# A change to a kernel

A Trainium2 kernel in raw Bass. Each change is traced through the code before it is run; then its result is given, and at the end why.

## The inputs

From the reference program:

~~~python
kernel_name = 'mk_conv_seq_d4_conv_nhwc768_r2_ee526c'
~~~

The reference program's inputs, by name, type and shape:

~~~text
x: float32 [2, 64, 64, 384]
L0_conv_w1: float32 [2, 8, 48, 48]
L0_conv_b1: float32 [2, 8, 48]
L0_conv_w2: float32 [2, 8, 48, 48]
L0_conv_b2: float32 [2, 8, 48]
L1_conv_ln1_g: float32 [384]
L1_conv_ln1_b: float32 [384]
L1_conv_ln2_g: float32 [384]
L1_conv_ln2_b: float32 [384]
L1_conv_w1: float32 [2, 8, 48, 48]
L1_conv_b1: float32 [2, 8, 48]
L1_conv_w2: float32 [2, 8, 48, 48]
L1_conv_b2: float32 [2, 8, 48]
L1_conv_mlp_w1: float32 [384, 1536]
L1_conv_mlp_b1: float32 [1536]
L1_conv_mlp_w2: float32 [1536, 384]
L1_conv_mlp_b2: float32 [384]
L2_conv_w1r: float32 [48, 48]
L2_conv_w1i: float32 [48, 48]
L2_conv_b1: float32 [48, 2]
L2_conv_w2r: float32 [48, 48]
L2_conv_w2i: float32 [48, 48]
L2_conv_b2: float32 [48, 2]
L3_conv_w1: float32 [8, 48, 48, 2]
L3_conv_b1: float32 [8, 48, 2]
L3_conv_w2: float32 [8, 48, 48, 2]
L3_conv_b2: float32 [8, 48, 2]
~~~

## The kernel

This version passes the check below. Parts that the changes do not touch are left out, as marked.

~~~python
from contextlib import ExitStack
import concourse.bass as bass
from concourse import mybir
ALU = mybir.AluOpType
ACT = mybir.ActivationFunctionType
F32 = mybir.dt.float32
F32R = mybir.dt.float32r
P = 128
BATCH, SIDE, CHANNELS = 2, 64, 384
BLOCKS, BLOCK = 8, 48
PAIR = 2 * BLOCK
PAIRS = CHANNELS // PAIR
ROWPAIRS = SIDE * SIDE // P
CHUNK = 4
CHUNKS = ROWPAIRS // CHUNK
HALF = SIDE // 2
HIDDEN = 4 * CHANNELS
KC, HC = CHANNELS // P, HIDDEN // P
TOKENS = 4 * P
TILES = BATCH * SIDE * SIDE // TOKENS
LAG = 2
WPART = 2 * CHANNELS
# ... lines 23 to 25 left out
ONE_GELU = 8.0
LN_EPS = 1e-5
(C_D1, C_ID, C_D2, C_D2A, C_D2B, C_D5, C_D6) = [P * n for n in range(7)]
C_D5P, C_D5P0, C_SIGN = 7 * P, 9 * P, 11 * P
C_COLS = C_SIGN + 5
ROWS = PAIR + 1
SECOND, BIAS = ROWS, ROWS + PAIR
# ... lines 33 to 38 stand in the diff
POST_BESIDE = (((), (1, 2)), ((3,), (4,)), ((5,), (6,)), ((7,), (8, 9)))
F1_BESIDE = ((0,), (1,), (2, 3), (4, 5), (6, 7))
class Layer:
    def __init__(self, index, kh, forward, inverse, act, shrink, norm, chain_base):
        self.index, self.kh = index, kh
        self.forward, self.inverse = forward, inverse
        self.act, self.shrink, self.norm = act, shrink, norm
        if kh == SIDE:
            self.groups = [(0, 1, 1, [(0, SIDE, C_D2A, [0]), (SIDE, SIDE, C_D2B, [0])],
                            [(0, 0, C_D5, SIDE, 0, True, True), (1, 0, C_D5, SIDE, SIDE, True, True)])]
            for s in range(1, HALF, 4):
                n = min(4, HALF - s)
                self.groups.append((s, n, 2, [(0, SIDE, C_D2, [0, 2]), (SIDE, SIDE, C_D2, [1, min(3, n - 1)])],
                                    [(j % 2, j // 2, C_D5, P, j * P, True, True) for j in range(n)]))
        else:
            self.groups = []
            for s in range(0, HALF, 4):
                rows = [(j * HALF, HALF, C_D2A if s + j == 0 else C_D2, [j]) for j in range(4)]
                items = [(j, 0, C_D5P0 if s + j == 0 else C_D5P, 2 * P, 2 * j * P, True, True) for j in range(2)]
                self.groups.append((s, 4, 1, rows, items))
# ... lines 59 to 64 stand in the diff
        body(i, False)
    body(count - 1, True)
def first_of(i):
    return isinstance(i, int) and i == 0
def wait_past(engine, semaphore, value):
    if not isinstance(value, int) or value > 0:
        engine.wait_ge(semaphore, value)
def make_layers():
    layers, base = [], 0
    for index, (kh, fwd, inv, act, shrink, norm) in enumerate([
            (SIDE, 1.0, 1.0 / (SIDE * SIDE), ACT.Relu, True, False),
            (HALF, 1.0 / SIDE, 1.0 / SIDE, ACT.Gelu, False, True),
            (SIDE, 1.0 / SIDE, 1.0 / SIDE, ACT.Relu, True, False),
# ... lines 78 to 83 stand in the diff
    with ExitStack() as ctx:
        def sb(name, shape):
            return ctx.enter_context(nc.sbuf_tensor(name, shape, F32))
        def sbr(name, shape):
            return ctx.enter_context(nc.sbuf_tensor(name, shape, F32R))
        def sem(name):
            return ctx.enter_context(nc.semaphore(name))
        after = [nc.dram_tensor(f"after_{n}", (BATCH, SIDE * SIDE, CHANNELS), F32).ap() for n in range(4)]
        layer_in = [x, after[0], after[2], after[3]]
        layer_out = [after[0], after[1], after[3], out]
        UNIT = ROWPAIRS * PAIR
        const = sb("const", [P, C_COLS])
# ... lines 96 to 110 stand in the diff
        w2h, w2l = sbr("w2h", [P, KC * HIDDEN]), sbr("w2l", [P, KC * HIDDEN])
        with ExitStack() as scope:
            def sb(name, shape, dtype=F32):
                return scope.enter_context(nc.sbuf_tensor(name, shape, dtype))
            with nc.sbuf_tensor("wraw", [P, WPART], F32) as wraw, \
                    nc.sbuf_tensor("st", [P, BATCH * ROWPAIRS, PAIRS, 6], F32) as st:
                pass
            sb("early", [P, 2 * 4 * CHANNELS])
            xs1 = sb("xs1", [P, UNIT])
            res = sb("res", [P, 2, UNIT])
# ... lines 121 to 127 stand in the diff
            v = sb("v", [P, SIDE, 2, HALF])
# ... lines 129 to 134 stand in the diff
                return scope.enter_context(nc.sbuf_tensor(name, shape, dtype))
            xm = sb("xm", [P, 2, 4, CHANNELS])
            g = sb("g", [P, 2, TOKENS])
            gl = sb("gl", [P, 4, TOKENS], F32R)
            xh = sb("xh", [P, 2, 4, CHANNELS])
            om = sb("om", [P, 2, 4, CHANNELS])
# ... lines 141 to 146 stand in the diff
        F6_BANKS = (M2_BANK, F5_BANK)
        TURN_BANKS, MM1_BANKS, MM2_BANKS = (6, 7), (4, 5), (0, 1, 2, 3)
        s_const, s_wts = sem("s_const"), sem("s_wts")
        basis_high, basis_low = sem("basis_high"), sem("basis_low")
        x_loaded = [[sem(f"x_loaded{b}{part}") for part in range(HALVES)] for b in range(BATCH)]
        stored = [[sem(f"stored{b}{part}") for part in range(HALVES)] for b in range(BATCH)]
        w_loaded, w_ready = sem("w_loaded"), sem("w_ready")
# ... lines 154 to 159 stand in the diff
        gcol_ready, shifted = sem("gcol_ready"), sem("shifted")
        centred, gained, ln_step, sum_ready = sem("centred"), sem("gained"), sem("ln_step"), sem("sum_ready")
        st_done, mv_ready, rs_step, rstd_ready = sem("st_done"), sem("mv_ready"), sem("rs_step"), sem("rstd_ready")
        wpart_loaded, wpart_high, wpart_low = sem("wpart_loaded"), sem("wpart_high"), sem("wpart_low")
        m_loaded = [sem("m_loaded0"), sem("m_loaded1")]
        m_stored = [sem("m_stored0"), sem("m_stored1")]
        st2_done, mv2_ready, rs2_step, rstd2_ready = sem("st2_done"), sem("mv2_ready"), sem("rs2_step"), sem("rstd2_ready")
        xh_ready, skip_ready = sem("xh_ready"), sem("skip_ready")
        turned, mt_ready, mt_high, mt_low = sem("turned"), sem("mt_ready"), sem("mt_high"), sem("mt_low")
        mm1_done, g_ready, g_high, g_low = sem("mm1_done"), sem("g_ready"), sem("g_high"), sem("g_low")
        mm2_done, om_ready = sem("mm2_done"), sem("om_ready")
        def basis(col, width=P):
            return const[:, col:col + width]
# ... lines 173 to 180 left out
        def half_view(a, b, i, part):
            n = ROWPAIRS // HALVES
# ... lines 183 to 190 left out
        def _(sp):
            sp.dma_start(const[:, :], consts).then_inc(s_const, 16)
            def load_weights(L, i):
                sp.dma_start(wstage[0:ROWS, :, :],
                             spectral[L.index].rearrange("(g k) p n -> p g k n", k=2)[:, bass.ds(i, 1)]
                             .rearrange("p o k n -> p (o k) n")).then_inc(w_loaded, 16)
            def load_half(L, b, i, part):
                sp.dma_start(half_buffer(xs[b], part),
                             half_view(layer_in[L.index], b, i, part)).then_inc(x_loaded[b][part], 16)
            def spectral_layer(L, loaded, following):
                if not loaded:
                    for part in range(HALVES):
                        load_half(L, 0, 0, part)
                    load_weights(L, 0)
                    for part in range(HALVES):
                        load_half(L, 1, 0, part)
                if L.index == 0:
# ... lines 208 to 214 stand in the diff
                            for part in range(HALVES):
                                sp.wait_ge(stored[0][part], 16 * PAIRS * (L.index + 1))
                            for r in range(2):
                                sp.dma_start(xm[:, r], tile_view(after[1], r)).then_inc(m_loaded[r], 16)
                        for part in range(HALVES):
                            sp.wait_ge(res_ready, CHUNKS * (L.units + b) + HALF_CHUNKS * (part + 1) + i * (2 * CHUNKS))
                            sp.dma_start(half_view(layer_out[L.index], b, i, part),
# ... lines 222 to 224 left out
                            elif following:
                                sp.wait_ge(stored[b][part], 16 * (PAIRS * L.index + 1))
                                load_half(following, b, 0, part)
                iterate(sp, PAIRS, body)
            def split_loads():
                for n in range(2 * WPARTS):
                    if n:
                        sp.wait_ge(wpart_low, n)
                    m = n % WPARTS
                    if n < WPARTS:
                        src = w1[m // 2 * P:(m // 2 + 1) * P, m % 2 * WPART:(m % 2 + 1) * WPART]
                    else:
                        src = w2[2 * m * P:2 * (m + 1) * P, :].rearrange("(k p) n -> p k n", p=P)
                    dst = wraw[:, :] if n < WPARTS else wraw[:, :].rearrange("p (k n) -> p k n", k=2)
                    sp.dma_start(dst, src).then_inc(wpart_loaded, 16)
# ... lines 240 to 250 stand in the diff
                            for n in range(2):
                                sp.wait_ge(m_stored[n], 16 * TILES // (2 * BATCH))
                            for part in range(HALVES):
                                load_half(layers[2], 0, 0, part)
                            load_weights(layers[2], 0)
                        sp.wait_ge(om_ready, 4 * (r + 1) + i * 8)
                        sp.dma_start(tile_view(after[2], 2 * i + r), om[:, r]).then_inc(m_stored[r], 16)
                        if not last:
                            sp.dma_start(xm[:, r], tile_view(after[1], 2 * i + (2 + r))).then_inc(m_loaded[r], 16)
                iterate(sp, TILES // 2, body)
                for r in range(2):
                    sp.wait_ge(m_stored[r], 16 * TILES // 2)
                for part in range(HALVES):
                    load_half(layers[2], 1, 0, part)
            spectral_layer(layers[0], False, layers[1])
            spectral_layer(layers[1], True, None)
            token_mlp_moves()
            spectral_layer(layers[2], True, layers[3])
            spectral_layer(layers[3], True, None)
            for b in range(BATCH):
                for part in range(HALVES):
                    sp.wait_ge(stored[b][part], 16 * PAIRS * 4)
        @block.tensor
        def _(pe):
            pe.wait_ge(s_const, 16)
            pe.wait_ge(basis_low, 1)
            def f1(L, b, i, k):
                if L.norm:
                    pe.wait_ge(centred, CHUNKS * b + k + 1 + i * (2 * CHUNKS))
                    src = res[:, b]
                else:
                    if k % HALF_CHUNKS == 0:
                        pe.wait_ge(x_loaded[b][k // HALF_CHUNKS], 16 * (PAIRS * L.index + 1) + i * 16)
                    src = xs[b]
                if k >= 2:
                    pe.wait_ge(y_ready, CHUNKS * (L.units + b) + k - 1 + i * (2 * CHUNKS))
                for j in range(CHUNK):
                    r = CHUNK * k + j
                    mm = pe.matmul(ps[0:PAIR, F1_BANKS[k % 2], j * P:(j + 1) * P],
                                   src[:, r * PAIR:(r + 1) * PAIR], basis(C_D1), start=True, stop=True)
                mm.then_inc(f1_done, 1)
            def post(L, b, i, t, beside):
# ... lines 293 to 298 left out
                if k >= 0:
# ... lines 300 to 302 left out
                    for m, (d, data) in enumerate([(d6h, vth), (d6h, vtl), (d6l, vth)]):
                        mm = pe.matmul(ps[:, F6_BANKS[k % 2], 0:CHUNK * PAIR], d[:, :], data[:, k % 2, :],
                                       start=m == 0, stop=m == 2)
                    mm.then_inc(f6_done, 1)
                if t < CHUNKS:
                    for j in range(CHUNK):
                        r = 2 * (CHUNK * t + j)
                        mm = pe.transpose(ps[:, TT_BANKS[t % 2], j * PAIR:(j + 1) * PAIR],
                                          v[0:PAIR, r:r + 2].rearrange("p a b c -> p (a b c)"),
                                          ident[0:PAIR, 0:PAIR])
                    mm.then_inc(tt_done, 1)
            def turn(r, i, k):
# ... lines 315 to 318 left out
                for j in range(4):
                    mm = pe.transpose(ps[:, TURN_BANKS[k % 2], j * P:(j + 1) * P],
                                      xh[:, r, j, k * P:(k + 1) * P], ident)
                mm.then_inc(turned, 1)
            def chain(L, b, i, before, after):
                done = L.chain + b * L.n
                step = 2 * L.n
# ... lines 326 to 328 left out
                for t in range(L.n + STAGES - 1):
                    k = t - 5
                    if 0 <= k < L.n:
                        pe.wait_ge(u_ready, done + k + 1 + i * step)
                        if k == 0 and before:
                            pe.wait_ge(res_ready, before_done + before[2] * (2 * CHUNKS))
                        if k >= 1:
                            pe.wait_ge(v_ready, done + k + i * step)
                        for half, pos, col, width, to, first, final in L.groups[k][4]:
                            mm = pe.matmul(ps[0:PAIR, F5_BANK, to:to + width],
                                           u[:, k % 2, half, pos * PAIR:(pos + 1) * PAIR],
                                           basis(col, width), start=first, stop=final)
                        mm.then_inc(f5_done, 1)
                    k = t - 4
                    if 0 <= k < L.n:
                        pe.wait_ge(h_ready, 2 * (done + k + 1) + i * (2 * step))
                        if k == 0 and before:
                            pe.wait_ge(res_ready, before_done - 1 + before[2] * (2 * CHUNKS))
                        npos = L.groups[k][2]
                        to = ps[:, M2_BANK, 0:npos * 2 * PAIR].rearrange("p (a q n c) -> p a q n c", a=2, q=npos, n=2)
                        for pos in range(npos):
                            for n in range(2):
                                mm = pe.matmul(to[:, :, pos, n], h[0:ROWS, k % 2, n, pos * P:(pos + 1) * P],
                                               w[0:ROWS, n, SECOND:BIAS].rearrange("p (a c) -> p a c", a=2),
                                               start=True, stop=True)
# ... lines 354 to 366 stand in the diff
                        pe.wait_ge(zs_ready, done + k + 1 + i * step)
                        for pos in range(L.groups[k][2]):
                            for n in range(2):
                                at, to = (2 * pos + n) * PAIR, (2 * n + pos) * P
                                mm = pe.transpose(ps[0:PAIR, T2_BANK, to:to + P], zs[:, k % 2, at:at + PAIR], ident)
                        mm.then_inc(t2_done, 1)
                    k = t - 1
                    if 0 <= k < L.n:
                        pe.wait_ge(z_ready, done + k + 1 + i * step)
                        npos = L.groups[k][2]
                        to = ps[:, F2_BANK, 0:npos * 2 * PAIR].rearrange("p (q n a c) -> p q n a c", q=npos, n=2, a=2)
                        src = z[:, k % 2, :].rearrange("p (s n c) -> p s n c", n=2, c=BLOCK)
                        for ri in range(2):
                            for p0, rows, col, slots in L.groups[k][3]:
                                stop = slots[-1] + 1
                                by = slots[1] - slots[0] if len(slots) > 1 else 1
                                mm = pe.matmul(to[p0:p0 + rows, :, :, ri], basis(col + ri * SIDE, rows),
                                               src[:, slots[0]:stop:by], start=True, stop=True)
                        mm.then_inc(f2_done, 1)
# ... lines 386 to 389 left out
                    if k < L.n:
# ... lines 391 to 395 left out
                        s0, slots = L.groups[k][0:2]
                        for j in range(slots):
                            mm = pe.transpose(ps[:, T_BANK, j * PAIR:(j + 1) * PAIR],
                                              y[0:PAIR, s0 + j].rearrange("p a b -> p (a b)"),
                                              ident[0:PAIR, 0:PAIR])
                        mm.then_inc(t_done, 1)
# ... lines 402 to 409 left out
            def spectral_layer(L, previous, following):
                if not previous:
                    for k in range(CHUNKS):
                        f1(L, 0, 0, k)
                    if L.index > 0:
                        pe.wait_ge(om_ready, 4 * TILES)
                def body(i, last):
                    before = (previous, 1, PAIRS - 1) if first_of(i) else (L, 1, i - 1)
# ... lines 418 to 420 left out
                iterate(pe, PAIRS, body)
                if not following:
                    for t in range(POST_STEPS):
                        post(L, 1, PAIRS - 1, t, False)
            def token_mlp():
                def first(r, i, n):
# ... lines 427 to 430 left out
                    for k in range(KC):
                        at = slice(k * HIDDEN + n * P, k * HIDDEN + (n + 1) * P)
                        for m, (a, b) in enumerate([(w1h, mth), (w1h, mtl), (w1l, mth)]):
                            mm = pe.matmul(ps[:, MM1_BANKS[n % 2], :], a[:, at], b[:, r, k, :],
                                           start=k == 0 and m == 0, stop=k == KC - 1 and m == 2)
                    mm.then_inc(mm1_done, 1)
                def second(r, i, n):
# ... lines 438 to 440 left out
                    at = slice(n * CHANNELS, (n + 1) * CHANNELS)
                    for j in range(4):
                        part = slice(j * P, (j + 1) * P)
                        for m, (a, b) in enumerate([(gh, w2h), (gh, w2l), (gl, w2h)]):
                            mm = pe.matmul(ps[:, MM2_BANKS[j], 0:CHANNELS], a[:, n % 4, part], b[:, at],
                                           start=n == 0 and m == 0, stop=n == HC - 1 and m == 2)
                        if n == HC - 1:
                            mm.then_inc(mm2_done, 1)
# ... lines 449 to 459 left out
                pe.wait_ge(res_ready, CHUNKS * layers[2].units)
                iterate(pe, TILES // 2, body)
            spectral_layer(layers[0], None, layers[1])
            spectral_layer(layers[1], layers[0], None)
            token_mlp()
            spectral_layer(layers[2], None, layers[3])
            spectral_layer(layers[3], layers[2], None)
        @block.scalar
        def _(act):
            def f1(L, b, i, k):
                act.wait_ge(f1_done, CHUNKS * (L.units + b) + k + 1 + i * (2 * CHUNKS))
                r = 2 * CHUNK * k
                to = y[0:PAIR].rearrange("p k a r -> p r a k")[:, r:r + 2 * CHUNK]
                src = ps[0:PAIR, F1_BANKS[k % 2], :].rearrange("p (r a k) -> p r a k", a=2, k=HALF)
                if not L.norm:
                    act.activation(to, src, ACT.Copy).then_inc(y_ready, 1)
# ... lines 476 to 478 left out
                act.activation(to, src, ACT.Identity, scale=gcol[0:PAIR, 0:1]).then_inc(y_ready, 1)
# ... lines 480 to 483 left out
            def post(L, b, i, t):
                if t < CHUNKS:
                    act.wait_ge(tt_done, CHUNKS * (L.units + b) + t + 1 + i * (2 * CHUNKS))
                    act.activation(vth[:, t % 2, :], ps[:, TT_BANKS[t % 2], 0:CHUNK * PAIR],
                                   ACT.Copy).then_inc(vt_high, 1)
            def turn(r, i, k):
                act.wait_ge(turned, KC * r + k + 1 + i * (2 * KC))
                act.activation(mt[:, k, :], ps[:, TURN_BANKS[k % 2], :], ACT.Identity,
                               scale=colp[:, HC + k:HC + k + 1],
                               bias=colp[:, HC + KC + k:HC + KC + k + 1]).then_inc(mt_ready, 1)
            def chain(L, b, i, before, after):
                done = L.chain + b * L.n
                step = 2 * L.n
                if before:
                    post(*before, 0)
                for t in range(L.n + STAGES - 1):
                    k = t - 5
                    if 0 <= k < L.n:
                        act.wait_ge(f5_done, done + k + 1 + i * step)
                        s0, slots = L.groups[k][0:2]
                        act.activation(v[0:PAIR].rearrange("p r a k -> p k a r")[:, s0:s0 + slots],
                                       ps[0:PAIR, F5_BANK, 0:slots * P].rearrange("p (k a r) -> p k a r", a=2, r=SIDE),
                                       ACT.Copy, scale=L.inverse).then_inc(v_ready, 1)
                    k = t - 3
                    if 0 <= k < L.n:
                        act.wait_ge(m1_done, done + k + 1 + i * step)
                        width = L.groups[k][2] * P
                        for n in range(2):
                            act.activation(h[0:ROWS, k % 2, n, 0:width],
                                           ps[0:ROWS, M1_BANK, n * 2 * P:n * 2 * P + width],
                                           L.act, bias=w[0:ROWS, n, BIAS:W_COLS]).then_inc(h_ready, 1)
                    k = t - 2
# ... lines 516 to 522 stand in the diff
                        for p in POST_BESIDE[t][0]:
                            post(*before, p)
                    k = t
                    if k < L.n:
                        act.wait_ge(t_done, done + k + 1 + i * step)
                        n = L.groups[k][1] * PAIR
                        act.activation(z[:, k % 2, 0:n], ps[:, T_BANK, 0:n], ACT.Copy).then_inc(z_ready, 1)
                    if before and t < len(POST_BESIDE):
                        for p in POST_BESIDE[t][1]:
                            post(*before, p)
                    if after and t >= L.n:
                        for p in F1_BESIDE[t - L.n]:
# ... lines 535 to 541 stand in the diff
                        act.activation(wpart(w1h, w2h, t - SPLIT_AT), wraw[:, :], ACT.Copy).then_inc(wpart_high, 1)
            def spectral_layer(L, previous, following):
                if not previous:
                    for k in range(CHUNKS):
                        f1(L, 0, 0, k)
                def body(i, last):
                    before = (previous, 1, PAIRS - 1) if first_of(i) else (L, 1, i - 1)
                    after = (L, 0, i + 1) if not last else (following, 0, 0)
                    chain(L, 0, i, before if before[0] else None, (L, 1, i))
                    chain(L, 1, i, (L, 0, i), after if after[0] else None)
                iterate(act, PAIRS, body)
                if not following:
                    for t in range(POST_STEPS):
                        post(L, 1, PAIRS - 1, t)
            def token_mlp():
                def first(r, i, n):
                    act.wait_ge(mm1_done, HC * r + n + 1 + i * (2 * HC))
                    wait_past(act, g_low, HC * r + n - 1 + i * (2 * HC))
                    act.activation(g[:, n % 2, :], ps[:, MM1_BANKS[n % 2], :], ACT.Gelu,
# ... lines 561 to 571 left out
                act.wait_ge(res_ready, CHUNKS * layers[2].units)
                iterate(act, TILES // 2, body)
            spectral_layer(layers[0], None, layers[1])
            spectral_layer(layers[1], layers[0], None)
            token_mlp()
            spectral_layer(layers[2], None, layers[3])
            spectral_layer(layers[3], layers[2], None)
        @block.vector
        def _(dve):
            dve.wait_ge(s_const, 16)
            dve.tensor_copy(d6h[:, :], basis(C_D6)).then_inc(basis_high, 1)
            dve.wait_ge(basis_high, 1)
            dve.tensor_tensor(d6l[:, :], basis(C_D6), d6h[:, :], ALU.subtract).then_inc(basis_low, 1)
            def chain(L, b, i, before, extra):
# ... lines 586 to 592 stand in the diff
                    k = t - 4
                    if 0 <= k < L.n:
                        dve.wait_ge(m2_done, done + k + 1 + i * step)
                        n = L.groups[k][2] * PAIR
                        if L.shrink:
                            dve.tensor_scalar(clamp[:, 0:2 * n], ps[:, M2_BANK, 0:2 * n], LAMBDA, -LAMBDA,
                                              ALU.min, ALU.max).then_inc(clamped, 1)
                            dve.wait_ge(clamped, shrunk + k + 1 + i * step)
                        for half in range(2):
                            rows = slice(half * SIDE, (half + 1) * SIDE)
                            for ri in range(2):
                                at = slice(ri * n, (ri + 1) * n)
                                to = u[ri * SIDE:(ri + 1) * SIDE, k % 2, half, 0:n]
                                if L.shrink:
                                    ins = dve.tensor_tensor(to, ps[rows, M2_BANK, at], clamp[rows, at], ALU.subtract)
# ... lines 608 to 613 stand in the diff
                        n = L.groups[k][2] * 2 * PAIR
                        dve.tensor_scalar(zs[:, k % 2, 0:n], ps[:, F2_BANK, 0:n],
                                          L.forward, None, ALU.mult).then_inc(zs_ready, 1)
                    if before and t < len(POST_BESIDE):
                        for p in POST_BESIDE[t][0] + POST_BESIDE[t][1]:
                            post(*before, p)
                    if before and before[0].index == 0:
# ... lines 621 to 625 left out
            def split(n):
                dve.wait_ge(wpart_high, n + 1)
                dve.tensor_tensor(wpart(w1l, w2l, n), wraw[:, :], wpart(w1h, w2h, n),
                                  ALU.subtract).then_inc(wpart_low, 1)
            def aggregate(b, part):
                n = ROWPAIRS // HALVES
                dve.wait_ge(st_done, (2 * PAIRS - 1 + b) * ROWPAIRS)
                for r in range(b * ROWPAIRS + part * n, b * ROWPAIRS + (part + 1) * n):
                    dve.bn_aggr(mv[:, r, :], st[:, r].rearrange("p a b -> p (a b)")).then_inc(mv_ready, 1)
            def centre(b, i, k):
                if k % HALF_CHUNKS == 0:
                    part = k // HALF_CHUNKS
                    dve.wait_ge(x_loaded[b][part], 16 * (PAIRS + 1) + i * 16)
                    dve.wait_ge(stored[b][part], 16 * PAIRS + i * 16)
                if k == 0:
                    if first_of(i):
                        dve.wait_ge(mv_ready, (b + 1) * ROWPAIRS)
                        dve.wait_ge(rstd_ready, b + 1)
                for r in range(k * CHUNK, (k + 1) * CHUNK):
                    at, row = slice(r * PAIR, (r + 1) * PAIR), b * ROWPAIRS + r
                    ins = dve.tensor_scalar(res[:, b, at], xs[b][:, at], mv[:, row, 0:1], rstd[:, row:row + 1],
                                            ALU.subtract, ALU.mult)
                ins.then_inc(centred, 1)
            def post(L, b, i, t):
                base = CHUNKS * (L.units + b)
                k = t - POST_SKEW
                if k == 0:
                    if L.norm:
                        dve.wait_ge(sum_ready, b + 1 + i * 2)
                    else:
                        for part in range(HALVES):
                            dve.wait_ge(x_loaded[b][part], 16 * (PAIRS * L.index + 1) + i * 16)
                    if not L.norm and not (L.index == 0 and first_of(i)):
                        for part in range(HALVES):
                            dve.wait_ge(stored[b][part], 16 * PAIRS * L.index + i * 16)
                if k >= 0:
                    dve.wait_ge(f6_done, base + k + 1 + i * (2 * CHUNKS))
                    at = slice(k * CHUNK * PAIR, (k + 1) * CHUNK * PAIR)
                    dve.tensor_tensor(res[:, b, at], ps[:, F6_BANKS[k % 2], 0:CHUNK * PAIR], xs[b][:, at],
                                      ALU.add).then_inc(res_ready, 1)
                if t < CHUNKS:
                    dve.wait_ge(vt_high, base + t + 1 + i * (2 * CHUNKS))
                    dve.tensor_tensor(vtl[:, t % 2, :], ps[:, TT_BANKS[t % 2], 0:CHUNK * PAIR], vth[:, t % 2, :],
                                      ALU.subtract).then_inc(vt_low, 1)
            def unit_statistics(b, i, k):
                dve.wait_ge(res_ready, CHUNKS * b + k + 1 + i * (2 * CHUNKS))
                for r in range(k * CHUNK, (k + 1) * CHUNK):
                    dve.bn_stats(st[:, b * ROWPAIRS + r, i if isinstance(i, int) else bass.ds(i, 1), :],
                                 res[:, b, r * PAIR:(r + 1) * PAIR]).then_inc(st_done, 1)
# ... lines 675 to 685 stand in the diff
                for j in range(4):
                    dve.tensor_scalar(xh[:, r, j, :], xm[:, r, j, :], mv2[:, r, j, 0:1], rstd2[:, r, j:j + 1],
                                      ALU.subtract, ALU.mult).then_inc(xh_ready, 1)
            def split_input(r, i, k):
                dve.wait_ge(mt_ready, KC * r + k + 1 + i * (2 * KC))
                dve.tensor_copy(mth[:, r, k, :], mt[:, k, :]).then_inc(mt_high, 1)
                dve.wait_ge(mt_high, KC * r + k + 1 + i * (2 * KC))
                dve.tensor_tensor(mtl[:, r, k, :], mt[:, k, :], mth[:, r, k, :],
                                  ALU.subtract).then_inc(mt_low, 1)
            def spectral_layer(L, previous, following):
# ... lines 696 to 698 left out
                def body(i, last):
                    first, second = {}, {}
                    if L.index == 0 and first_of(i):
                        first = {SPLIT_AT + t: [lambda t=t: split(t)] for t in range(2 * WPARTS)}
# ... lines 703 to 710 left out
                    if L.index == 0 and last:
                        second = centre_steps(0, 0)
                        second.update({4 + part: [lambda part=part: aggregate(0, part)] for part in range(HALVES)})
                    before = (previous, 1, PAIRS - 1) if first_of(i) else (L, 1, i - 1)
                    chain(L, 0, i, before if before[0] else None, first)
                    chain(L, 1, i, (L, 0, i), second)
                iterate(dve, PAIRS, body)
                if not following:
                    for t in range(POST_STEPS):
                        post(L, 1, PAIRS - 1, t)
                        if L.norm and t < KC:
                            split_input(0, 0, t)
            def token_mlp():
                def split_hidden(r, i, n):
                    dve.wait_ge(g_high, HC * r + n + 1 + i * (2 * HC))
                    dve.tensor_tensor(gl[:, n % 4, :], g[:, n % 2, :], gh[:, n % 4, :],
                                      ALU.subtract).then_inc(g_low, 1)
                def results(r, i):
                    if r == 0 and first_of(i):
                        for part in range(HALVES):
                            dve.wait_ge(stored[1][part], 16 * PAIRS * 2)
                    dve.wait_ge(skip_ready, r + 1 + i * 2)
                    wait_past(dve, m_stored[r], i * 16)
                    for j in range(4):
                        dve.wait_ge(mm2_done, 4 * r + j + 1 + i * 8)
                        dve.tensor_tensor(om[:, r, j, :], ps[:, MM2_BANKS[j], 0:CHANNELS], xm[:, r, j, :],
                                          ALU.add).then_inc(om_ready, 1)
# ... lines 738 to 752 left out
            spectral_layer(layers[0], None, layers[1])
            spectral_layer(layers[1], layers[0], None)
            token_mlp()
            spectral_layer(layers[2], None, layers[3])
            spectral_layer(layers[3], layers[2], None)
        @block.gpsimd
        def _(pool):
            pool.memset(power[:, :], -0.5).then_inc(rs_step, 1)
            pool.memset(eps[:, :], LN_EPS).then_inc(rs_step, 1)
            pool.wait_ge(s_const, 16)
            def weights(L, i):
                pool.wait_ge(w_loaded, 16 * (PAIRS * L.index + 1) + i * 16)
                wait_past(pool, m2_done, L.chain + i * (2 * L.n))
                real = C_SIGN + (1 if L.act == ACT.Gelu else 0)
                imag = SECOND + BLOCK
                src, to = wstage[0:ROWS], w[0:ROWS]
                pool.tensor_tensor(to[:, :, 0:BLOCK], src[:, :, 0:BLOCK],
                                   const[0:ROWS, C_SIGN:C_SIGN + 1].unsqueeze(1).to_broadcast([ROWS, 2, BLOCK]),
                                   ALU.mult).then_inc(w_ready, 1)
                pool.tensor_copy(to[:, :, BLOCK:ROWS], src[:, :, BLOCK:ROWS]).then_inc(w_ready, 1)
                pool.tensor_scalar(to[:, :, SECOND:imag], src[:, :, SECOND:imag], const[0:ROWS, real:real + 1], None,
                                   ALU.mult).then_inc(w_ready, 1)
                if L.act == ACT.Gelu:
                    pool.tensor_scalar(to[:, :, imag:BIAS], src[:, :, imag:BIAS],
                                       const[0:ROWS, C_SIGN + 2:C_SIGN + 3], None, ALU.mult).then_inc(w_ready, 1)
# ... lines 778 to 783 stand in the diff
                pool.tensor_tensor(gcol[0:PAIR, :], lncol[0:PAIR, bass.ds(i, 1), :].rearrange("p o a -> p (o a)"),
                                   const[0:PAIR, C_SIGN + 3:C_SIGN + 5], ALU.mult).then_inc(gcol_ready, 1)
            def gain(b, i):
                rv = res[:, b, :].rearrange("p (r c) -> p r c", c=PAIR)
                gain = lnrow[:, 0:1, bass.ds(i * PAIR, PAIR)].to_broadcast([P, ROWPAIRS, PAIR])
                pool.wait_ge(f1_done, CHUNKS * (layers[1].units + b + 1) + i * (2 * CHUNKS))
                pool.tensor_tensor(rv, rv, gain, ALU.mult).then_inc(gained, 1)
            def residual(b, i):
                xv = xs[b][:, :].rearrange("p (r c) -> p r c", c=PAIR)
                rv = res[:, b, :].rearrange("p (r c) -> p r c", c=PAIR)
                shift = lnrow[:, 1:2, bass.ds(i * PAIR, PAIR)].to_broadcast([P, ROWPAIRS, PAIR])
                pool.wait_ge(gained, b + 1 + i * 2)
                pool.tensor_tensor(xv, xv, rv, ALU.add).then_inc(ln_step, 1)
                pool.wait_ge(ln_step, b + 1 + i * 2)
                pool.tensor_tensor(xv, xv, shift, ALU.add).then_inc(sum_ready, 1)
            def spectral_layer(L, previous, following):
                def body(i, last):
                    if L.norm:
                        gain(1, i)
                        residual(1, i)
                    if not last:
                        if L.norm:
                            norm_columns(i + 1)
                        weights(L, i + 1)
                        if L.norm:
                            gain(0, i + 1)
# ... lines 810 to 816 stand in the diff
                        if following.norm:
                            gain(0, 0)
                            root(1)
                            residual(0, 0)
                if not previous:
                    weights(L, 0)
                iterate(pool, PAIRS, body)
# ... lines 824 to 841 stand in the diff
            spectral_layer(layers[0], None, layers[1])
            spectral_layer(layers[1], layers[0], None)
            token_mlp()
            spectral_layer(layers[2], None, layers[3])
            spectral_layer(layers[3], layers[2], None)
def host_constants():
    import numpy as np
    n, f = np.arange(SIDE), 2 * np.pi / SIDE
# ... lines 850 to 852 left out
    d1 = np.kron(np.eye(2), col.reshape(SIDE, SIDE))
    inv = 2 * col.transpose(1, 2, 0)
    inv[:, 0] /= 2
    d6 = np.kron(np.eye(2), inv.reshape(SIDE, SIDE))
    c, s = np.cos(f * np.outer(n, n)), np.sin(f * np.outer(n, n))
    o = np.zeros((SIDE, SIDE))
# ... lines 859 to 862 left out
    def pair(first):
        m = np.zeros((2, 2, HALF, 2, 2 * SIDE))
        for slot, d in enumerate((first, d5)):
            m[:, slot, :, slot, :] = d.reshape(2, SIDE, 2 * SIDE)[:, :HALF]
        return m.reshape(P, 4 * SIDE)
    sign = np.ones((P, 5))
    sign[BLOCK:PAIR, 0:2] = -1
    sign[ONE_ROW, 1:3] = 1 / ONE_GELU
    sign[:, 4] = SIDE
    return np.concatenate([d1, np.eye(P), d2, d2a, d2b, d5, d6, pair(d5), pair(d5a), sign],
                          1).astype(np.float32)
def pack_spectral(w1, b1, w2, b2, one):
    import numpy as np
    t = np.zeros((BLOCKS, ROWS, W_COLS), np.float32)
    for row in range(2):
        rows = slice(row * BLOCK, (row + 1) * BLOCK)
        for to in range(2):
            t[:, rows, to * BLOCK:(to + 1) * BLOCK] = w1[row ^ to]
            t[:, rows, SECOND + to * BLOCK:SECOND + (to + 1) * BLOCK] = w2[row ^ to]
        t[:, ONE_ROW, SECOND + row * BLOCK:SECOND + (row + 1) * BLOCK] = b2[row]
# ... lines 883 to 885 left out
def kernel(**inputs):
# ... lines 887 to 901 left out
    arrays = {
        "x": a["x"].reshape(BATCH, SIDE * SIDE, CHANNELS),
# ... lines 904 to 906 left out
        "lncol": np.stack([a["L1_conv_ln1_g"], a["L1_conv_ln1_b"]], 1).reshape(PAIRS, PAIR, 2).transpose(1, 0, 2),
# ... lines 908 to 911 left out
        "b2": a["L1_conv_mlp_b2"],
# ... lines 913 to 916 left out
    out = nc.dram_tensor("out", (BATCH, SIDE * SIDE, CHANNELS), F32, kind="ExternalOutput").ap()
    build(nc, *args, out)
    r = run_bass_kernel_spmd(nc, [arrays], core_ids=[0])
    return np.asarray(r.results[0]["out"]).reshape(BATCH, SIDE, SIDE, CHANNELS)
~~~

## The check

Each version is built for the chip and then run in the instruction-level simulator with its race detector on. The run must end, and the outputs must be finite and agree with the reference within bounds. A version can fail by a data race, a semaphore race, a deadlock, NaN or inf, wrong values, a read of memory that it has not written, or a refusal by the build. The simulator fills memory that was never written with NaN and refuses most reads of bytes that still belong to an earlier tile.

## Change 1, to the kernel above

~~~diff
--- before.py
+++ after.py
@@ -33,6 +33,7 @@
 W_COLS = BIAS + 1
 HALVES = 2
 HALF_CHUNKS = CHUNKS // HALVES
+W_STEPS = 8
 STAGES = 6
 POST_SKEW = 2
 POST_STEPS = CHUNKS + POST_SKEW
@@ -59,6 +60,8 @@
         self.units = index * 2 * PAIRS
         self.chain = chain_base
         self.n = len(self.groups)
+        self.split = kh == SIDE
+        self.skip = 0
 def iterate(engine, count, body):
     body(0, False)
     with engine.Fori(1, count - 1) as i:
@@ -78,6 +81,8 @@
             (SIDE, 1.0 / SIDE, 1.0 / SIDE, ACT.Relu, True, False)]):
         layers.append(Layer(index, kh, fwd, inv, act, shrink, norm, base))
         base += 2 * PAIRS * layers[-1].n
+        if index > 1:
+            layers[-1].skip = 2 * PAIRS * layers[1].n
     return layers
 def build(nc, x, consts, spectral, ln1, lncol_in, cols, w1, w2, b2, out):
     layers = make_layers()
@@ -96,15 +101,14 @@
         lnrow = sb("lnrow", [P, 2, CHANNELS])
         lncol = sb("lncol", [P, PAIRS, 2])
         gcol = sb("gcol", [P, 2])
-        b2row = sb("b2row", [P, CHANNELS])
         colp = sb("colp", [P, HC + 2 * KC])
-        stat = sb("stat", [P, 2, 4, 6])
+        stat = sb("stat", [P, 4, 6])
         mv = sb("mv", [P, BATCH * ROWPAIRS, 2])
         rstd = sb("rstd", [P, BATCH * ROWPAIRS])
         mv2 = sb("mv2", [P, 2, 4, 2])
         rstd2 = sb("rstd2", [P, 2, 4])
-        power = sb("power", [P, BATCH * ROWPAIRS])
-        eps = sb("eps", [P, BATCH * ROWPAIRS])
+        power = sb("power", [P, 1])
+        eps = sb("eps", [P, 1])
         counts = sb("counts", [P, 4])
         d6h, d6l = sbr("d6h", [P, P]), sbr("d6l", [P, P])
         w1h, w1l = sbr("w1h", [P, KC * HIDDEN]), sbr("w1l", [P, KC * HIDDEN])
@@ -121,7 +125,9 @@
             y = sb("y", [P, HALF, 2, SIDE])
             z = sb("z", [P, 2, 4 * PAIR])
             zs = sb("zs", [P, 2, 4 * PAIR])
-            zf = sb("zf", [P, 2, 2, 2 * P])
+            with nc.sbuf_tensor("zf", [P, 2, 2, 2 * P], F32) as zf:
+                pass
+            zfh, zfl = sb("zfh", [P, 2, 2, 2 * P], F32R), sb("zfl", [P, 2, 2, 2 * P], F32R)
             h = sb("h", [P, 2, 2, 2 * P])
             clamp = sb("clamp", [P, 4 * PAIR])
             u = sb("u", [P, 2, 2, 2 * PAIR])
@@ -129,6 +135,7 @@
             vth, vtl = sb("vth", [P, 2, CHUNK * PAIR], F32R), sb("vtl", [P, 2, CHUNK * PAIR], F32R)
             wstage = sb("wstage", [P, 2, W_COLS])
             w = sb("w", [P, 2, W_COLS])
+            wh, wl = sb("wh", [P, 2, ROWS], F32R), sb("wl", [P, 2, ROWS], F32R)
             xs = (sb("xs0", [P, UNIT]), xs1)
         with ExitStack() as scope:
             def sb(name, shape, dtype=F32):
@@ -141,6 +148,7 @@
             mt = sb("mt", [P, KC, TOKENS])
             mth, mtl = sb("mth", [P, 2, KC, TOKENS], F32R), sb("mtl", [P, 2, KC, TOKENS], F32R)
             gh = sb("gh", [P, 4, TOKENS], F32R)
+            b2row = sb("b2row", [P, CHANNELS])
         ps = ctx.enter_context(nc.psum_tensor("ps", [P, 8, 512], F32))
         T_BANK, F2_BANK, T2_BANK, M1_BANK, M2_BANK, F5_BANK = range(6)
         F1_BANKS = TT_BANKS = (6, 7)
@@ -154,6 +162,7 @@
         f1_done, t_done, f2_done, m1_done = sem("f1_done"), sem("t_done"), sem("f2_done"), sem("m1_done")
         m2_done, f5_done, tt_done, f6_done = sem("m2_done"), sem("f5_done"), sem("tt_done"), sem("f6_done")
         y_ready, z_ready, zf_ready, h_ready = sem("y_ready"), sem("z_ready"), sem("zf_ready"), sem("h_ready")
+        zf_low = sem("zf_low")
         clamped, u_ready, v_ready = sem("clamped"), sem("u_ready"), sem("v_ready")
         vt_high, vt_low, res_ready = sem("vt_high"), sem("vt_low"), sem("res_ready")
         t2_done, zs_ready = sem("t2_done"), sem("zs_ready")
@@ -208,7 +217,7 @@
                     split_loads()
                 def body(i, last):
                     if not last or following:
-                        sp.wait_ge(w_ready, 5 * (PAIRS * L.index + 1) + i * 5)
+                        sp.wait_ge(w_ready, W_STEPS * (PAIRS * L.index + 1) + i * W_STEPS)
                         load_weights(following if last else L, 0 if last else i + 1)
                     for b in range(BATCH):
                         if L.index == 1 and last and b == 1:
@@ -240,11 +249,11 @@
                 sp.dma_start(lnrow[:, :, :], ln1.rearrange("a c -> (a c)").partition_broadcast(P)
                              .rearrange("p (a c) -> p a c", a=2)).then_inc(s_wts, 16)
                 sp.dma_start(lncol[0:PAIR, :, :], lncol_in).then_inc(s_wts, 16)
-                sp.dma_start(b2row[:, :], b2.partition_broadcast(P)).then_inc(s_wts, 16)
                 sp.dma_start(colp[:, :], cols).then_inc(s_wts, 16)
             def token_mlp_moves():
                 for part in range(HALVES):
                     sp.wait_ge(stored[1][part], 16 * PAIRS * 2)
+                sp.dma_start(b2row[:, :], b2.partition_broadcast(P)).then_inc(s_wts, 16)
                 def body(i, last):
                     for r in range(2):
                         if last and r == 1:
@@ -354,13 +363,19 @@
                         mm.then_inc(m2_done, 1)
                     k = t - 3
                     if 0 <= k < L.n:
-                        pe.wait_ge(zf_ready, done + k + 1 + i * step)
+                        if L.split:
+                            pe.wait_ge(zf_low, done - L.skip + k + 1 + i * step)
+                        else:
+                            pe.wait_ge(zf_ready, done + k + 1 + i * step)
                         if k == 0 and b == 0:
-                            pe.wait_ge(w_ready, 5 * (PAIRS * L.index + 1) + i * 5)
+                            pe.wait_ge(w_ready, W_STEPS * (PAIRS * L.index + 1) + i * W_STEPS)
                         width = L.groups[k][2] * P
                         for n in range(2):
-                            mm = pe.matmul(ps[0:ROWS, M1_BANK, n * 2 * P:n * 2 * P + width], w[0:PAIR, n, 0:ROWS],
-                                           zf[0:PAIR, k % 2, n, 0:width], start=True, stop=True)
+                            to = ps[0:ROWS, M1_BANK, n * 2 * P:n * 2 * P + width]
+                            parts = [(wh, zfh), (wh, zfl), (wl, zfh)] if L.split else [(w, zf)]
+                            for m, (weight, data) in enumerate(parts):
+                                mm = pe.matmul(to, weight[0:PAIR, n, 0:ROWS], data[0:PAIR, k % 2, n, 0:width],
+                                               start=m == 0, stop=m == len(parts) - 1)
                         mm.then_inc(m1_done, 1)
                     k = t - 2
                     if 0 <= k < L.n:
@@ -516,7 +531,7 @@
                     if 0 <= k < L.n:
                         act.wait_ge(t2_done, done + k + 1 + i * step)
                         width = L.groups[k][2] * P
-                        act.activation(zf[0:PAIR, k % 2, :, 0:width],
+                        act.activation((zfh if L.split else zf)[0:PAIR, k % 2, :, 0:width],
                                        ps[0:PAIR, T2_BANK, :].rearrange("p (n m) -> p n m", n=2)[:, :, 0:width],
                                        ACT.Copy).then_inc(zf_ready, 1)
                     if before and t < len(POST_BESIDE):
@@ -535,7 +550,7 @@
                             f1(*after, p)
                     if L.norm and not after and 0 <= t - L.n - 1 < KC:
                         if t == L.n + 1:
-                            act.wait_ge(s_wts, 64)
+                            act.wait_ge(s_wts, 48)
                         turn(0, 0, t - L.n - 1)
                     if L.index == 0 and b == 0 and first_of(i) and 0 <= t - SPLIT_AT < 2 * WPARTS:
                         act.wait_ge(wpart_loaded, 16 * (t - SPLIT_AT + 1))
@@ -586,7 +601,7 @@
                 done = L.chain + b * L.n
                 step = 2 * L.n
                 urgent = L.norm or isinstance(i, int) and i == PAIRS - 1
-                shrunk = done if L.index == 0 else done - 2 * PAIRS * layers[1].n
+                shrunk = done - L.skip
                 if before:
                     post(*before, 0)
                 for t in range(L.n + STAGES - 1):
@@ -608,6 +623,13 @@
                                 else:
                                     ins = dve.tensor_copy(to, ps[rows, M2_BANK, at])
                         ins.then_inc(u_ready, 1)
+                    k = t - 2
+                    if 0 <= k < L.n and L.split:
+                        dve.wait_ge(zf_ready, done + k + 1 + i * step)
+                        width = L.groups[k][2] * P
+                        dve.tensor_tensor(zfl[0:PAIR, k % 2, :, 0:width],
+                                          ps[0:PAIR, T2_BANK, :].rearrange("p (n m) -> p n m", n=2)[:, :, 0:width],
+                                          zfh[0:PAIR, k % 2, :, 0:width], ALU.subtract).then_inc(zf_low, 1)
                     k = t - 1
                     if 0 <= k < L.n:
                         dve.wait_ge(f2_done, done + k + 1 + i * step)
@@ -675,11 +697,11 @@
             def statistics(r, i):
                 dve.wait_ge(m_loaded[r], 16 + i * 16)
                 for j in range(4):
-                    dve.bn_stats(stat[:, r, j, :], xm[:, r, j, :]).then_inc(st2_done, 1)
+                    dve.bn_stats(stat[:, j, :], xm[:, r, j, :]).then_inc(st2_done, 1)
                 dve.wait_ge(st2_done, 4 * (r + 1) + i * 8)
-                dve.tensor_copy(counts[:, :], stat[:, r, :, 0])
+                dve.tensor_copy(counts[:, :], stat[:, :, 0])
                 for j in range(4):
-                    dve.bn_aggr(mv2[:, r, j, :], stat[:, r, j, :]).then_inc(mv2_ready, 1)
+                    dve.bn_aggr(mv2[:, r, j, :], stat[:, j, :]).then_inc(mv2_ready, 1)
             def normalise(r, i):
                 dve.wait_ge(mv2_ready, 4 * (r + 1) + i * 8)
                 dve.wait_ge(rstd2_ready, r + 1 + i * 2)
@@ -778,6 +800,13 @@
                 else:
                     pool.tensor_copy(to[:, :, imag:BIAS], src[:, :, imag:BIAS]).then_inc(w_ready, 1)
                 pool.tensor_copy(to[:, :, BIAS:], src[:, :, BIAS:]).then_inc(w_ready, 1)
+                high = wh[0:PAIR]
+                pool.tensor_tensor(high[:, :, 0:BLOCK], src[0:PAIR, :, 0:BLOCK],
+                                   const[0:PAIR, C_SIGN:C_SIGN + 1].unsqueeze(1).to_broadcast([PAIR, 2, BLOCK]),
+                                   ALU.mult).then_inc(w_ready, 1)
+                pool.tensor_copy(high[:, :, BLOCK:ROWS], src[0:PAIR, :, BLOCK:ROWS]).then_inc(w_ready, 1)
+                pool.wait_ge(w_ready, W_STEPS * (PAIRS * L.index + 1) - 1 + i * W_STEPS)
+                pool.tensor_tensor(wl[0:PAIR], to[0:PAIR, :, 0:ROWS], high, ALU.subtract).then_inc(w_ready, 1)
             def norm_columns(i):
                 if not first_of(i):
                     pool.wait_ge(shifted, i * 2)
@@ -810,7 +839,7 @@
                             residual(0, i + 1)
                     elif following:
                         if following.norm:
-                            pool.wait_ge(s_wts, 64)
+                            pool.wait_ge(s_wts, 48)
                             norm_columns(0)
                             root(0)
                         weights(following, 0)
@@ -824,18 +853,19 @@
             def root(b):
                 at = slice(b * ROWPAIRS, (b + 1) * ROWPAIRS)
                 pool.wait_ge(mv_ready, (b + 1) * ROWPAIRS)
-                pool.tensor_tensor(rstd[:, at], mv[:, at, 1], eps[:, at], ALU.add).then_inc(rs_step, 1)
+                pool.tensor_tensor(rstd[:, at], mv[:, at, 1], eps[:, :].to_broadcast([P, ROWPAIRS]), ALU.add).then_inc(rs_step, 1)
                 pool.wait_ge(rs_step, 3 + b)
-                pool.tensor_tensor(rstd[:, at], rstd[:, at], power[:, at], ALU.pow).then_inc(rstd_ready, 1)
+                pool.tensor_tensor(rstd[:, at], rstd[:, at], power[:, :].to_broadcast([P, ROWPAIRS]), ALU.pow).then_inc(rstd_ready, 1)
             def token_mlp():
                 def root2(r, i):
                     pool.wait_ge(mv2_ready, 4 * (r + 1) + i * 8)
-                    pool.tensor_tensor(rstd2[:, r, :], mv2[:, r, :, 1], eps[:, 0:4], ALU.add).then_inc(rs2_step, 1)
+                    pool.tensor_tensor(rstd2[:, r, :], mv2[:, r, :, 1], eps[:, :].to_broadcast([P, 4]), ALU.add).then_inc(rs2_step, 1)
                     pool.wait_ge(rs2_step, r + 1 + i * 2)
-                    pool.tensor_tensor(rstd2[:, r, :], rstd2[:, r, :], power[:, 0:4], ALU.pow).then_inc(rstd2_ready, 1)
+                    pool.tensor_tensor(rstd2[:, r, :], rstd2[:, r, :], power[:, :].to_broadcast([P, 4]), ALU.pow).then_inc(rstd2_ready, 1)
                     pool.wait_ge(xh_ready, 4 * (r + 1) + i * 8)
                     pool.tensor_tensor(xm[:, r], xm[:, r], b2row[:, :].unsqueeze(1).to_broadcast([P, 4, CHANNELS]),
                                        ALU.add).then_inc(skip_ready, 1)
+                pool.wait_ge(s_wts, 64)
                 with pool.Fori(0, TILES // 2) as i:
                     root2(0, i)
                     root2(1, i)
~~~

### Trace

1. The hunks, in order.
 - `W_STEPS = 8`; `self.split`, true for kh == SIDE (layers 0, 2, 3); `self.skip`, nonzero for layers 2 and 3.
 - `b2row` moves from the permanent set to the end of the MLP scope. `stat` loses its r axis, and `power` and `eps` shrink to one column.
 - `zf` becomes a name over the bytes of `zfh`; `zfl`, `wh`, `wl` and semaphore `zf_low` are new.
 - SP: the `w_ready` wait uses 8. The b2row DMA leaves the early weight loads for the head of `token_mlp_moves`.
 - PE: M1 uses three float32r products in split layers and waits on `zf_low`.
 - ACT: writes `zfh` or `zf`; its `s_wts` wait becomes 48.
 - DVE: `shrunk` is reworded; a new subtraction reads T2_BANK and writes `zfl`; `statistics` uses the smaller `stat`.
 - Pool: three more weight steps, `s_wts` 48 before `norm_columns(0)`, broadcast operands, and `pool.wait_ge(s_wts, 64)` before the MLP loop.

2. `w_ready`. `weights` has five increments: sign product, copy, scale, the Gelu-or-copy branch, bias copy. The high product, high copy and `wl` make eight. The inner wait for i=0, layer 0 is 8·1−1 = 7, met only after the seven earlier increments; in layer 2, i=3, it is 8·(8+1)−1+24 = 95. The counts agree. SP reloads `wstage` only after the eighth, so the new reads of it are covered. Before overwriting `wh` and `wl`, Pool waits for `m2_done` of the preceding unit; PE finishes matmuls in program order, so M1 has read them.

3. `zf_low`. Only split layers increment it, with PAIRS = 4, so layer 2's chain of 8·(n0+n1) less skip 8·n1 gives 8·n0, the number actually raised in layer 0. Layer 3 gives 8·(n0+n2). The rewritten `shrunk` is the same number as before for layers 0, 2 and 3; layer 1 has `shrink` False.

4. T2_BANK. ACT reads it and raises `zf_ready`; DVE waits for that, reads, and raises `zf_low`. PE's next T2 write follows its M1 wait on `zf_low` for the previous k in the same step. So all three engines are kept apart, as the Trainium skill's PSUM page demands per bank and quadrant. The subtraction has one PSUM input, which that page allows. `zfh` slot reuse: ACT waits `m1_done` for t−3 before writing t−2, which covers the reader of t−4 and DVE's read.

5. Could the new DVE wait close a cycle inside a chain? At step t DVE waits `zf_ready` for t−2. ACT gives it at step t after `t2_done` for t−2; PE gives that after `zs_ready` for t−2, which DVE raised at step t−1, and after `zf_low` for t−3, also step t−1. No loop.

6. Space. Permanent buffers: const 5652, lnrow 3072, lncol 32, gcol 8, colp 72, stat 96, mv 512, rstd 256, mv2 64, rstd2 32, power and eps 8, counts 16, d6 pair 1024, four weight tensors 73728: 84572 bytes. First scope: early 12288, xs1 12288, res 24576, y 16384, z and zs 6144, zfh and zfl 8192, h 4096, clamp 1536, u 3072, v 16384, vth and vtl 6144, wstage and w 3104, wh and wl 1552, xs0 12288: 128048. The sum is 212620, against about 208 KiB usable. It just fits; rounding each buffer to 32 bytes adds 212 and still fits.

7. Overlays. Past `res`, `b2row` sits at 38912 to 40448, over the last 512 bytes of `u` and the first 1024 of `v`. Its DMA waits for `stored[1]` = 128, the end of layer 1's last output, so PE has read both by then. In layer 2, `om_ready` follows `skip_ready`, so Pool's read of b2row is over before `u` or `v` is rewritten. `zfl` lies over the end of `mtl`, whose readers precede `om_ready`. No race here.

8. `s_wts`. The early loads are now lnrow, lncol and colp: 48. Pool waits 48 before layer 1's first columns, and everything up to `stored[1]` depends on them, so b2row cannot help fill 48. The fourth DMA raises it to 64. Is 64 reached before somebody needs Pool past its new wait?

9. Who needs Pool's `root2(0, 0)`? It alone raises `rstd2_ready`, and it now stands behind `pool.wait_ge(s_wts, 64)`. `normalise(0, 0)` on DVE has `dve.wait_ge(rstd2_ready, r + 1 + i * 2)`, value 1, then writes `xh`. PE's `turn` transposes `xh` and raises `turned`. ACT's `turn` waits `turned` ≥ 1.

10. When does ACT call it? `if L.norm and not after and 0 <= t - L.n - 1 < KC:` then `turn(0, 0, t - L.n - 1)`. Layer 1 has norm and `following` None. In its last body, i=3, `after` is (None, 0, 0), so the b=1 chain gets None. With n = 8 groups, the call falls at t = 9, inside layer 1's final chain. ACT runs `post(L, 1, PAIRS - 1, t)` only after that chain. SP's early `tile_view(after[1], r)` loads of `xm` and DVE's `split_input(0, 0, t)` within layer 1's posts show the same prefetch of MLP tile 0.

11. Now SP. b2row is issued after `sp.wait_ge(stored[1][part], 16 * PAIRS * 2)`, that is 128 on both parts. The last 16 of each come from the store of pair 3, batch 1, which waits `res_ready`. DVE raises that in the post, after `f6_done`, which needs `vth` from ACT's post via `vt_high`. ACT is still at `turn(0, 0, 0)`.

12. The circle: ACT's turn needs `turned`; PE's turn needs `xh`; DVE's normalise needs `rstd2_ready`; Pool needs `s_wts` 64; SP needs `stored[1]` 128; that needs ACT's final post, behind the turn. Before the change all four weight loads were early and `root2` had no such wait, so the circle was open. PE's wait lines in `turn` and the DVE placement of `normalise` are left out. Had PE no wait, `xh` would be read unordered; wherever DVE runs normalise before the turn, it stops at `rstd2_ready`, also ahead of layer 1's posts.

13. Remaining: `statistics` reuses `stat` for r=0 and r=1 on the one VectorE queue, and that queue is FIFO; the left-out call order decides how closely the two follow each other. The broadcasts of `eps` and `power` read columns memset before `rs_step` 3. Neither is reached earlier than the circle in a way that fails for certain.

14. Weighing: steps 2 to 8 close. The cycle of step 12 arises on every schedule, because every link is a semaphore count with one source or the program order of one engine. Layers 0 and most of 1 should run, then all engines should stop at the end of layer 1. Forecast: deadlock.

Verdict before the run: it deadlocks (chance of passing: 4 in 100).

### Result

The version deadlocked.

~~~text
DeadlockException: Deadlock detected!
simulate(): machine quiescent with 37 timeline(s) still parked — deadlock:
  core 0 I-13679: parked on SemWait { wait: SyncWait { sync_type: semaphore, id: 158, ant_name: Some("turned"), wait_mode: sem_ge_imm, wait_value: Some(1), wait_reg: None }, receive_overhead_ns: 8 }
  core 0 I-18200: parked on SemWait { wait: SyncWait { sync_type: semaphore, id: 155, ant_name: Some("rstd2_ready"), wait_mode: sem_ge_imm, wait_value: Some(1), wait_reg: None }, receive_overhead_ns: 7 }
[cut]
~~~

## Trying a fix

Step 12 found this circle. The printed part of the message, which is cut, parks I-13679 on `turned` 1 and I-18200 on `rstd2_ready` 1; both fit it. `pool.wait_ge(s_wts, 64)` guards `b2row`, which only the addition reads, so the wait belongs directly before that addition.

~~~diff
--- before.py
+++ after.py
@@ -864,7 +864,7 @@
                     pool.tensor_tensor(rstd2[:, r, :], rstd2[:, r, :], power[:, :].to_broadcast([P, 4]), ALU.pow).then_inc(rstd2_ready, 1)
                     pool.wait_ge(xh_ready, 4 * (r + 1) + i * 8)
+                    pool.wait_ge(s_wts, 64)
                     pool.tensor_tensor(xm[:, r], xm[:, r], b2row[:, :].unsqueeze(1).to_broadcast([P, 4, CHANNELS]),
                                        ALU.add).then_inc(skip_ready, 1)
-                pool.wait_ge(s_wts, 64)
                 with pool.Fori(0, TILES // 2) as i:
                     root2(0, i)
~~~

Pool can raise `rstd2_ready` to 1 before the last stores, so the turn, the final posts and the `b2row` load can follow in that order. Only `skip_ready` waits for 64, and its printed reader `results(0, 0)` waits for `stored[1]` anyway. The risk is `root2(1, 0)`, now behind the first addition: a left-out `normalise(1, 0)` inside layer 1 would deadlock again. It likely stands in the MLP. No space or count changes, so a pass is likely. Chance of passing: 85 in 100.

The patched version passed the check.

The run confirms that the circle is open and that the guessed place of the left-out `normalise(1, 0)` closes no other one; the patched version was not run on a chip. The patch cures the fault and keeps the whole change. The first addition, and `root2(1, 0)` behind it, still come only after the `b2row` load; the addition must, because it reads `b2row`. Keeping `b2row` permanent instead would need 1536 bytes, more than step 6 leaves.

## Why change 1 failed

The rule comes from the code: a wait must not stand ahead of a signal that its own fulfilment needs. Before the change all four weight loads were early, and Pool waited for 64 only ahead of layer 1's `norm_columns(0)`, not at `root2`. The waits are real instructions, so a chip would hang too (not run); the Trainium skill's page on debugging hangs names an unsatisfiable set of semaphore waits as a cause.

The trace in hindsight. The forecast of a deadlock was right, with the real cause; step 12 decided it, from steps 8 to 11. Recounted: 84572 + 128048 = 212620 bytes of about 208 KiB, `b2row` at 38912 past `res`, 48 and 64 on `s_wts`, 128 on `stored[1]`, and t = 9. Step 12 rested partly on left-out lines, PE's waits in `turn` and the place of `normalise`, and said so. Step 13 left the smaller `stat` open; the patched version keeps it and passed, so the simulator raised no objection there, which says nothing of a chip. The new space and overlays also stand in the patched version.

To carry over. When a load is moved later, for instance to reuse memory, and an engine waits for it, check which signals that engine still owes to the work that must finish before the load is issued, and whether the new wait stands ahead of them.
